# A change to a kernel

A Trainium2 kernel in raw Bass. Each change is traced through the code before it is run; then its result is given, and at the end why.

## The kernel

This version passes the check below. Parts that the changes do not touch are left out, as marked.

~~~python
import concourse.bass as bass
from concourse import mybir
import math
from contextlib import ExitStack
from dataclasses import dataclass
FP32 = mybir.dt.float32
FP32R = mybir.dt.float32r
BF16 = mybir.dt.bfloat16
U8 = mybir.dt.uint8
ALU = mybir.AluOpType
ACT = mybir.ActivationFunctionType
AX = mybir.AxisListType
P = 128
B, T, D = 8, 512, 256
TT = T // P
DC = D // P
H = 16
GH = 4
NG = H // GH
MLP = 4 * D
MC = MLP // P
# ... lines 22 to 24 left out
HD = 16
# ... lines 26 to 32 left out
NJ = 2
HB = P // NJ
DTL = NS
TAPS = 4
HID = (int(2 / 3 * 2 * D) + 63) // 64 * 64
HC = HID // P
MOD0, MOD1, MOD2, MOD3 = 0, 4 * DC, 10 * DC, 16 * DC
# ... lines 40 to 49 left out
    def at(self, name, n):
        return self.of[name], self.batch * self.each.get(name, 0) + n
# ... lines 52 to 101 left out
    def transpose(self, nc, pe, ident, c, to):
        if c == 0:
            pe.wait_ge(*self.S.at("xn", TT))
        for t in range(TT):
            last = nc.tensor.transpose(to[:, t * P:(t + 1) * P], self.xn[:, t, c * P:(c + 1) * P], ident[:, :])
        last.then_inc(self.S["hT_filled"], 1)
# ... lines 108 to 122 left out
        self.S, self.ident, self.half, self.eps = S, ident, half, eps
        self.st = sb("ln_stats", [P, 2, TT, 6], FP32)
        self.mv = sb("ln_mean_var", [P, 2, TT, 2], FP32)
        self.ve = sb("ln_var_eps", [P, 2, TT], FP32)
        self.rs = sb("ln_rstd", [P, 2, TT], FP32)
        self.xn = sb("ln_xn", [P, TT, D], FP32)
# ... lines 129 to 132 left out
        S = self.S
# ... lines 134 to 139 left out
        S = self.S
# ... lines 141 to 147 left out
        S = self.S
# ... lines 149 to 152 left out
        nc.gpsimd.tensor_tensor(self.rs[:, n, :], self.ve[:, n, :], self.half[:, :], ALU.pow).then_inc(S["rstd"], 1)
    def tensor(self, nc, pe, n, banks):
        S = self.S
# ... lines 156 to 162 left out
        S = self.S
# ... lines 164 to 169 left out
        self.norm, self.x, self.mod, self.hT = norm, consts["x"], consts["mod"], hT
        self.mod0, self.n_mod, self.scale, self.shift = mod0, n_mod, scale, shift
        self.cur = sb("cur_ahead", [P, n_mod], FP32)
# ... lines 173 to 205 left out
        self.S, self.mod, self.columns = S, mod, columns
        self.rows = sb("gate_rows", [P, len(columns), D], FP32)
        self.dram = nc.dram_tensor(f"{tag}_gates_dram", (B, len(columns), D), FP32, kind="Internal").ap()
    def columns_out(self, sp):
        for k, column in enumerate(self.columns):
            for c in range(DC):
                sp.dma_start(self.dram[:, k, c * P:(c + 1) * P].rearrange("b p -> p b"),
                             self.mod[:, :, column + c],
                             allow_slow_non_contiguous=True).then_inc(self.S["gate_out"], 16)
# ... lines 215 to 220 left out
def residual(nc, dve, S, banks, bias, gate, tmp, x_b, n, filled):
    steps = (bias is not None) + (gate is not None) + 1
    for k in range(2):
        done = 2 * steps * n + steps * k
        dve.wait_ge(*S.at(filled, k + 1))
        y = banks[k] if len(banks[k].shape) == 3 else banks[k].rearrange("p (t n) -> p t n", t=2)
        over = lambda row: row.unsqueeze(1).broadcast_to([P, 2, D])
        rows = [(row, op) for row, op in ((bias, ALU.add), (gate, ALU.mult)) if row is not None]
        for n_row, (row, op) in enumerate(rows):
            nc.vector.tensor_tensor(tmp[:, k, :, :], tmp[:, k, :, :] if n_row else y, over(row), op)\
                .then_inc(S["res"], 1)
            dve.wait_ge(*S.at("res", done + n_row + 1))
        x = x_b[:, 2 * k:2 * k + 2, :]
        nc.vector.tensor_tensor(x, x, tmp[:, k, :, :], ALU.add).then_inc(S["res"], 1)
    dve.wait_ge(*S.at("res", 2 * steps * (n + 1)))
AHEAD_AT = 5
def mlp_tensor(nc, pe, S, banks, hT, w1, w2, g, norm, ahead=None):
# ... lines 238 to 264 left out
class Modulation:
    FIRST, REST = range(0, MOD1), range(MOD1, MODS)
    def __init__(self, nc, consts, io, sb, banks):
        self.nc, self.io, self.c = nc, io, consts
        self.mod, self.ident, self.ones = consts["mod"], consts["ident"], consts["ones"]
        self.w = sb("mod_w", [P, DC, MODS * P], FP32)
        self.bias = sb("mod_bias", [P, MODS], FP32)
# ... lines 272 to 284 left out
        cols = slice((self.FIRST, self.REST)[n].start * P, (self.FIRST, self.REST)[n].stop * P)
# ... lines 286 to 317 left out
    def silu(self, act):
# ... lines 319 to 369 left out
def narrow_attention_layer(nc, consts, io, tag, mod0, eps, masked, pool_of, regions):
    ident, ones, mod = consts["ident"], consts["ones"], consts["mod"]
# ... lines 372 to 375 left out
    if masked:
        scale1, shift1, gate1, scale2, shift2, gate2 = DC, 0, 2 * DC, 4 * DC, 3 * DC, 5 * DC
    else:
        scale1, shift1, gate1, scale2, shift2, gate2 = 0, DC, None, 2 * DC, 3 * DC, None
# ... lines 380 to 384 left out
    SLOTS = 3 * GH
# ... lines 386 to 391 left out
    RES_STEPS = 3 if gated else 2
# ... lines 393 to 398 left out
    if True:
# ... lines 400 to 402 left out
        w1 = sb("w1", [P, DC, MLP], FP32)
        w2 = sb("w2", [P, MC, D], FP32)
# ... lines 405 to 407 left out
        cur = sb("cur", [P, n_mod], FP32)
# ... lines 409 to 420 left out
        tmp = sb("res_tmp", [P, 2, 2, D], FP32)
        pm = sb("q_valid", [P, T], FP32) if masked else None
        scratch = nc.dram_tensor(f"{tag}_parts_dram", (DC, 2, P, SPLIT, T), BF16, kind="Internal").ap()
        psum = consts["psum"]
        bank = [psum[:, n, :] for n in range(8)]
# ... lines 426 to 434 left out
        S = Semaphores(pool_of, LN_SEMS + [
            "load", "ones", "ones_in", "zeroed", "late", "cur", "gate_out", "gate_rows", "qk_filled", "v_filled", "qk", "part1", "rest", "part2",
            "part3", "v", "parts_out0", "parts_out1", "parts_out2", "parts_out3", "stacks0", "stacks1", "valid_in",
            "mask_in", "max_filled", "max_taken", "maxT_filled", "max_part1", "max_part2", "max_rows", "st_filled",
            "exp", "av", "oT", "sum_filled", "rec", "rec_rep", "head_filled", "oT_norm", "y_filled", "res", "up_filled", "gelu",
            "down_filled", "mlp_out", "mlp_res"], {
# ... lines 441 to 449 left out
        norm = Norm(sb, S, ident, consts["half"], eps)
        hT, hT_mlp = sb("hT", [P, DC, T], FP32), sb("hT_mlp", [P, DC, T], FP32)
        ahead = NormAhead(norm, consts, sb, hT, mod0, n_mod, scale1, shift1)
        gates = Gates(nc, tag, sb, S, mod, [mod0 + gate1, mod0 + gate2]) if gated else None
# ... lines 454 to 460 left out
        def late_sync(sp):
            for to, of in ((w1, "w1"), (w2, "w2")):
                sp.dma_start(to[:, :, :], io[tag + of].rearrange("(c p) n -> p c n", p=P)).then_inc(S["late"], 16)
            for to, of in ((bo, "bo"), (b2, "b2")):
                sp.dma_start(to[:, :], io[tag + of].unsqueeze(0).broadcast_to([P, D])).then_inc(S["late"], 16)
            sp.dma_start(b1[:, :], io[tag + "b1"]).then_inc(S["late"], 16)
            if gated:
                gates.columns_out(sp)
            sp.wait_ge(*S.at("zeroed", 1))
            wo_v = io[tag + "wo"].rearrange("(g j d) n -> j d g n", j=GH, d=HD)
            for j in range(GH):
                sp.dma_start(wo[j * 2 * HD:j * 2 * HD + HD, :, :], wo_v[j]).then_inc(S["late"], 16)
# ... lines 473 to 654 left out
        first = First(
            S=S, load=load, sync=first_sync, rstd=lambda pool: norm.gpsimd(nc, pool, 0),
            stats=lambda dve: ahead.stats(nc, dve, 0, 0), scaled=lambda dve: ahead.scaled(nc, dve, 0, 0),
            xn=norm.xn, hT=hT, cur=ahead.cur, scale=scale1, shift=shift1,
# ... lines 659 to 725 left out
        def mlp_residual(pool, x_b):
            over = lambda row: row.unsqueeze(1).broadcast_to([P, 2, D])
            for k in range(2):
                done = RES_STEPS * k - 2 * RES_STEPS
                half, x_half = tmp[:, k, :, :], x_b[:, 2 * k:2 * k + 2, :]
                pool.wait_ge(*S.at("mlp_out", k - 1))
                nc.gpsimd.tensor_tensor(half, half, over(b2[:, :]), ALU.add).then_inc(S["mlp_res"], 1)
                pool.wait_ge(*S.at("mlp_res", done + 1))
                if gated:
                    nc.gpsimd.tensor_tensor(half, half, over(gates.rows[:, 1, :]), ALU.mult).then_inc(S["mlp_res"], 1)
                    pool.wait_ge(*S.at("mlp_res", done + 2))
                nc.gpsimd.tensor_tensor(x_half, x_half, half, ALU.add).then_inc(S["mlp_res"], 1)
        def sync_batch(sp, b, F):
            more, more2, x_b = about(b)
# ... lines 740 to 757 left out
        def gpsimd_batch(pool, b, F):
            more, more2, x_b = about(b)
# ... lines 760 to 774 left out
        def vector_batch(dve, b, F):
            more, more2, x_b = about(b)
# ... lines 777 to 794 left out
                    nc.vector.tensor_copy(cur[:, :], mod[:, b, mod0:mod0 + n_mod]).then_inc(S["cur"], 1)
# ... lines 796 to 852 left out
        def scalar_batch(act, b, F):
            more, more2, x_b = about(b)
# ... lines 855 to 857 left out
            for n in range(0, TILES, 2):
# ... lines 859 to 861 left out
                nc.scalar.activation(probs[:, n % SLOTS:n % SLOTS + 2, :], pair(n), ACT.Exp,
                                     scale=float(HD) ** -0.5).then_inc(S["exp"], 1)
# ... lines 864 to 882 left out
            for j in range(MC):
# ... lines 884 to 889 left out
                nc.scalar.activation(g[:, j, :], bank[UP_BANKS[j % 4]],
                                     ACT.Gelu_apprx_tanh if masked else ACT.Gelu,
                                     bias=b1[:, j:j + 1]).then_inc(S["gelu"], 1)
# ... lines 893 to 903 left out
        def tensor_batch(pe, b, F):
            more, more2, x_b = about(b)
            def slot_free(pe, slot):
                of = slot - len(LATE_RING)
                rows = sum(rows_slot(gg) < of for gg in range(1, NG))
# ... lines 909 to 949 left out
            def spread(gg):
# ... lines 951 to 953 left out
                for t in range(TT):
                    rows = rec_rep[:, gg, t, :, :].rearrange("p j r -> p (j r)")
# ... lines 956 to 1087 left out
def wide_attention_layer(nc, consts, io, tag, mod0, eps, pool_of, regions):
    ident, ones, mod, x = consts["ident"], consts["ones"], consts["mod"], consts["x"]
    shift1, scale1, gate1, shift2, scale2, gate2 = (k * DC for k in range(6))
    n_mod = 6 * DC
    PAIRS = H // 2
    UNITS = PAIRS * TT
# ... lines 1094 to 1096 left out
    SLOTS = 4
# ... lines 1098 to 1104 left out
    RES_STEPS = 3
    if True:
# ... lines 1107 to 1109 left out
        w1 = sb("w1", [P, DC, MLP], FP32)
        w2 = sb("w2", [P, MC, D], FP32)
        bo, b2 = (sb(n, [P, D], FP32) for n in ("bo", "b2"))
        b1 = sb("b1", [P, MC], FP32)
        cur = sb("cur", [P, n_mod], FP32)
# ... lines 1115 to 1121 left out
        tmp = sb("res_tmp", [P, 2, 2, D], FP32)
        psum = consts["psum"]
        bank = [psum[:, n, :] for n in range(8)]
        S = Semaphores(pool_of, LN_SEMS + [
            "load", "late", "cur", "gate_out", "gate_rows", "proj_filled", "proj", "st_filled", "neg_max", "exp", "rec",
            "normed", "tr_filled0", "tr_filled1", "probs_T0", "probs_T1", "av", "oT", "y_filled", "res", "up_filled",
            "gelu", "down_filled"], {
            "cur_ahead": 1, "stats": 2 * TT, "aggr": 2 * TT, "var_eps": 2, "rstd": 2, "xn": 2 * TT, "hT_filled": 2 * DC,
            "hT": 2 * DC, "cur": 1, "gate_rows": 16, "proj_filled": PROJ, "proj": PROJ,
# ... lines 1131 to 1133 left out
        norm = Norm(sb, S, ident, consts["half"], eps)
        hT, hT_mlp = sb("hT", [P, DC, T], FP32), sb("hT_mlp", [P, DC, T], FP32)
        ahead = NormAhead(norm, consts, sb, hT, mod0, n_mod, scale1, shift1)
        gates = Gates(nc, tag, sb, S, mod, [mod0 + gate1, mod0 + gate2])
# ... lines 1138 to 1143 left out
        def late_sync(sp):
            for to, of in ((wo, "wo"), (w1, "w1"), (w2, "w2")):
                sp.dma_start(to[:, :, :], io[tag + of].rearrange("(c p) n -> p c n", p=P)).then_inc(S["late"], 16)
            for to, of in ((bo, "bo"), (b2, "b2")):
                sp.dma_start(to[:, :], io[tag + of].unsqueeze(0).broadcast_to([P, D])).then_inc(S["late"], 16)
            sp.dma_start(b1[:, :], io[tag + "b1"]).then_inc(S["late"], 16)
        def project(pair, which, to):
            cols = slice(pair * P, (pair + 1) * P)
# ... lines 1152 to 1163 left out
        def projected(pair, which, of):
# ... lines 1165 to 1169 left out
            else:
                half = slice(pair % 2 * 2, pair % 2 * 2 + 2)
# ... lines 1172 to 1183 left out
        def exponential(u):
            for j in range(2):
                nc.scalar.activation(probs[:, u % SLOTS, j, :], bank[QK + 2 * (u % 2) + j], ACT.Exp,
                                     bias=neg_max[:, u % SLOTS, j:j + 1],
# ... lines 1188 to 1225 left out
        first = First(
            S=S, load=load, sync=nothing, rstd=lambda pool: norm.gpsimd(nc, pool, 0),
            stats=lambda dve: ahead.stats(nc, dve, 0, 0), scaled=lambda dve: ahead.scaled(nc, dve, 0, 0),
            xn=norm.xn, hT=hT, cur=ahead.cur, scale=scale1, shift=shift1, gpsimd=first_gpsimd,
# ... lines 1230 to 1236 left out
        def sync_batch(sp, b, F):
            more, n_mlp, x_b = about(b)
# ... lines 1239 to 1241 left out
            if S.batch:
                sp.wait_ge(*S.at("res", 0))
# ... lines 1244 to 1249 left out
        def gpsimd_batch(pool, b, F):
            more, n_mlp, x_b = about(b)
# ... lines 1252 to 1263 left out
            if F:
                pool.wait_ge(*S.at("oT", PAIRS))
                pool.wait_ge(*S.at("rstd", n_mlp + 1))
                F.gpsimd(pool)
                F.gpsimd_second(pool)
        def vector_batch(dve, b, F):
            more, n_mlp, x_b = about(b)
            nc.vector.tensor_copy(cur[:, :], mod[:, bass.ds(b, 1), mod0:mod0 + n_mod]
                                  .rearrange("p b m -> p (b m)")).then_inc(S["cur"], 1)
# ... lines 1273 to 1299 left out
            dve.wait_ge(*S.at("gate_rows", 16))
# ... lines 1301 to 1316 left out
        def scalar_batch(act, b, F):
            more, n_mlp, x_b = about(b)
# ... lines 1319 to 1327 left out
            for u in range(UNITS):
# ... lines 1329 to 1341 left out
                if u in AHEAD_AT_UNIT and more:
                    c = AHEAD_AT_UNIT.index(u)
                    act.wait_ge(*S.at("cur_ahead", 1))
                    act.wait_ge(*S.at("hT_filled", c + 1))
                    nc.scalar.activation(hT[:, c, :], bank[PROJ_BANK], ACT.Identity,
                                         bias=ahead.cur[:, shift1 + c:shift1 + c + 1],
                                         scale=ahead.cur[:, scale1 + c:scale1 + c + 1]).then_inc(S["hT"], 1)
# ... lines 1349 to 1355 left out
            act.wait_ge(*S.at("cur", 1))
# ... lines 1357 to 1361 left out
            for j in range(MC):
                if j == 1 and F:
                    F.scalar_gelu(act)
                act.wait_ge(*S.at("up_filled", j + 1))
                nc.scalar.activation(g[:, j, :], bank[UP_BANKS[j % 4]], ACT.Gelu,
                                     bias=b1[:, j:j + 1]).then_inc(S["gelu"], 1)
# ... lines 1368 to 1374 left out
        def tensor_batch(pe, b, F):
            more, n_mlp, x_b = about(b)
# ... lines 1377 to 1411 left out
            def project_ahead(u):
# ... lines 1413 to 1415 left out
                elif S.batch:
                    pe.wait_ge(*S.at("res", 1 - RES_STEPS))
                project(pair_of(m), m % 3, bank[PROJ_BANK])
            def rows_ahead(u):
# ... lines 1420 to 1426 left out
                if u in AHEAD_AT_UNIT and more:
                    c = AHEAD_AT_UNIT.index(u)
                    if c == 0:
                        pe.wait_ge(*S.at("proj", IN_LOOP))
                        pe.wait_ge(*S.at("xn", TT))
# ... lines 1432 to 1436 left out
                    last.then_inc(S["hT_filled"], 1)
# ... lines 1438 to 1467 left out
            for t in range(TT):
                last = project_out(t, range(PAIRS - 1, PAIRS))
                if t % 2:
                    last.then_inc(S["y_filled"], 1)
# ... lines 1472 to 1486 left out
            for j in range(MC):
# ... lines 1488 to 1492 left out
                last.then_inc(S["up_filled"], 1)
                if j == LEAD_AT_UP and more:
                    pe.wait_ge(*S.at("proj", IN_LOOP + 2))
                    pe.wait_ge(*S.at("res", 2 * 3))
# ... lines 1497 to 1508 left out
            for t in range(TT):
                for j in range(MC):
                    last = nc.tensor.matmul(bank[6 + t // 2][:, (t % 2) * D:(t % 2 + 1) * D],
                                            g[:, j, t * P:(t + 1) * P], w2[:, j, :],
                                            start=(j == 0), stop=(j == MC - 1))
                    if t % 2 and j == MC - 1:
                        last.then_inc(S["down_filled"], 1)
# ... lines 1516 to 1520 left out
        def body(following):
            for part in (range(JOINED), range(JOINED, B)):
                F = following if part.stop == B else None
# ... lines 1524 to 1543 left out
                            scalar_batch(act, b, F)
                    @block.tensor
                    def _(pe):
                        for b in part:
                            S.batch = b - part.start
                            tensor_batch(pe, b, F)
# ... lines 1550 to 1556 stand in the diff
    PAD = TAPS - 1
    GROUPS = NS // NJ
    UNITS = 2 * GROUPS * IC
    OPS = TT * NJ
    DECAYS, HS, HCS, CS = 3, 3, 4, 4
    PAIRS_AHEAD = 6
    RES_STEPS = 2
    ADDED_AT = tuple(range(4 * IC, 8 * IC, IC))
# ... lines 1565 to 1571 stand in the diff
    CUR_AFTER = UNITS // 4
    SKEW = 2
    ROWS = DTL + 2 * NS
    dt_rows = (slice(0, DTL), slice(2 * NS, 2 * NS + DTL))
    c_rows = (slice(DTL, DTL + NS), slice(0, NS))
    b_rows = (slice(DTL + NS, DTL + 2 * NS), slice(NS, 2 * NS))
    x_cols = (slice(0, ROWS), slice(DTL, DTL + ROWS))
    half = lambda k: slice(HB * k, HB * (k + 1))
# ... lines 1580 to 1582 left out
    if True:
        sb = Arena(nc, tag, regions)
# ... lines 1585 to 1588 left out
        w1, w2 = sb("w1", [P, DC, HID], FP32), sb("w2", [P, DC, HID], FP32)
        w3 = sb("w3", [P, HC, D], FP32)
# ... lines 1591 to 1594 left out
        cur = sb("cur", [P, n_mod], FP32)
# ... lines 1596 to 1602 left out
        S = Semaphores(pool_of, LN_SEMS + [
            "zeroed", "load", "load_a", "a_neg", "gather", "late", "cur", "gate_out", "gate_rows", "pads", "in_filled", "in_taken", "tap0", "taps", "xs",
            "dc_filled", "dc", "bT_filled", "bT", "c_out", "dt_filled", "dt", "y_first", "y_init", "dtx",
            "dtxT_filled", "dtxT", "zero", "c_rep", "dtxB", "dtxB_pool", "decay", "bx_filled", "scan",
            "hc", "hc_last", "norm_bias", "mlp_add", "y_sum", "y_added", "gated", "y_filled", "res", "up_filled", "silu", "prod",
            "down_filled"], {
            "cur_ahead": 1, "stats": 2 * TT, "aggr": 2 * TT, "var_eps": 2, "rstd": 2, "xn": 2 * TT, "hT_filled": 2 * DC,
# ... lines 1610 to 1619 left out
        psum = consts["psum"]
        bank = [psum[:, n, :] for n in range(8)]
# ... lines 1622 to 1629 left out
        norm = Norm(sb, S, ident, consts["half"], eps)
        hT = sb("hT", [P, DC, T], FP32)
        ahead = NormAhead(norm, consts, sb, hT, mod0, n_mod, scale1, shift1)
        dc = sb("dt_and_c", [ROWS, 2, T], FP32)
        gates = Gates(nc, tag, sb, S, mod, [mod0 + gate1, mod0 + gate2])
        hT_mlp = sb("hT_mlp", [P, DC, T], FP32)
        tmp = sb("res_tmp", [P, 2, 2, D], FP32)
        hid = sb("hid", [P, HC, T], FP32)
# ... lines 1638 to 1645 left out
        hc = sb("hc", [P, HCS, 2, T], FP32)
        mlp_tmp = hc[:, HCS - 1, :, :].rearrange("p s (t n) -> p s t n", n=D)
# ... lines 1648 to 1662 left out
        def late_sync(sp):
            for to, of in ((wout, "wout"), (w1, "w1"), (w2, "w2"), (w3, "w3")):
                sp.dma_start(to[:, :, :], io[tag + of].rearrange("(c p) n -> p c n", p=P)).then_inc(S["late"], 16)
        def gather_columns(dve):
            for k in range(2):
                nc.vector.tensor_copy(gather[half(k), :], ident[half(k), half(k)]).then_inc(S["gather"], 1)
        def negative_a(act):
# ... lines 1670 to 1672 left out
            nc.scalar.activation(a_neg[:, :, :, :], a_neg[:, :, :, :], ACT.Copy, scale=-1.0).then_inc(S["a_neg"], 1)
            act.wait_ge(*S.at("a_neg", 2))
        def scale_pair(q):
            k, c = q // IC, q % IC
            w, g, _ = split(k * IC)
            for op in (2 * c, 2 * c + 1)[0:NJ - pool_ops(k) if c == IC - 1 else NJ]:
                t, j = op // NJ, op % NJ
                nc.scalar.activation(dtx_B[:, (k + 1) % 2, t, :, j, :],
                                     dtx_T[:, w, t, :].rearrange("p (b d) -> p b d", d=HB), ACT.Copy,
                                     scale=b_T[:, w, t, NJ * g + j:NJ * g + j + 1]).then_inc(S["dtxB"], 1)
        def scale_last(k, ops):
            w, g, _ = split(k * IC)
            t = TT - 1
            for j in ops:
                nc.gpsimd.tensor_scalar(dtx_B[:, (k + 1) % 2, t, :, j, :],
                                        dtx_T[:, w, t, :].rearrange("p (b d) -> p b d", d=HB),
                                        b_T[:, w, t, NJ * g + j:NJ * g + j + 1], 1.0,
                                        ALU.mult, ALU.mult).then_inc(S["dtxB_pool"], 1)
        def decay_unit(i):
            w, g, c = split(i)
            for s in range(2):
                nc.scalar.activation(decay[:, i % DECAYS, s, 1:T], dt_rep[:, w, c, s, 1:T], ACT.Exp,
                                     scale=a_neg[:, g, c, s:s + 1]).then_inc(S["decay"], 1)
        def c_of(i):
            return c_rep[:, i // IC % CS, :].unsqueeze(1).broadcast_to([P, 2, T])
        def fill_bx(i):
            k, c = i // IC, i % IC
            for s in range(2):
                for t in range(TT):
                    last = nc.tensor.transpose(
                        bx_psum(i)[:, s, t * P:(t + 1) * P],
                        dtx_B[:, (k + 1) % 2, t, 2 * c + s, :, :].rearrange("p j d -> p (j d)"), ident[:, :])
            last.then_inc(S["bx_filled"], 1)
        def between_sync(sp):
# ... lines 1707 to 1709 left out
            for c in range(IC):
                sp.wait_ge(*S.at("dt", c + 1))
                for s in range(2):
                    for j in range(NJ):
                        sp.dma_start(dt_rep[half(j), :, c, s, :], dt_all[half(s), c, :, :]).then_inc(s_dt_rep[c], 16)
            sp.wait_ge(*S.at("c_out", 32))
        def pads(pool):
# ... lines 1717 to 1723 stand in the diff
            if end:
                norm.gpsimd(nc, pool, 1 if begin else 0)
            if begin:
                pool.wait_ge(*S.at("taps", 2 * (TAPS - 1) * IC))
                nc.gpsimd.memset(decay[:, :, :, 0:1], 0.0).then_inc(S["zero"], 1)
# ... lines 1729 to 1733 left out
        def convolve(dve):
            dve.wait_ge(*S.at("pads", 2))
            for c in range(IC):
                for j in range(1, TAPS):
                    for w in range(2):
# ... lines 1739 to 1743 left out
                        nc.vector.scalar_tensor_tensor(xs[:, c, w, :], src, cw[:, c, j:j + 1], xs[:, c, w, :],
                                                       ALU.mult, ALU.add).then_inc(S["taps"], 1)
        def between_vector(dve, x_end, nxt, gate):
            end, begin = x_end is not None, nxt < B
            if end:
                for c in range(IC):
# ... lines 1750 to 1755 stand in the diff
                nc.vector.scalar_tensor_tensor(y[:, c, :], xs[:, c, 1, ::-1], dp[:, c:c + 1], y[:, c, :],
                                               ALU.mult, ALU.add).then_inc(S["y_init"], 1)
            if end:
                dve.wait_ge(*S.at("gate_rows", 16))
                residual(nc, dve, S, [psum[:, 4, :], psum[:, 5, :]], None, gates.rows[:, 0, :], tmp, x_end, 0,
                         "y_filled")
                norm.stats(nc, dve, x_end, 1 if begin else 0)
# ... lines 1763 to 1765 left out
            if end:
                norm.scaled(nc, dve, x_end, 1 if begin else 0)
            if begin:
                for c in range(IC // 2, IC):
                    y_init(c)
                for c in range(IC):
                    dve.wait_ge(*S.at("dt", c + 1))
                    dve.wait_ge(*S.at("y_init", c + 1))
                    nc.vector.tensor_tensor(xs[:, c, :, :], dt_all[:, c, :, :], xs[:, c, :, :],
                                            ALU.mult).then_inc(S["dtx"], 1)
            if end:
                for j in range(HC):
# ... lines 1778 to 1785 stand in the diff
                act.wait_ge(*S.at("in_filled", c + 1))
                nc.scalar.activation(xp[:, c, PAD:PAD + T], bank[banks[c]], ACT.Copy).then_inc(S["in_taken"], 1)
                act.wait_ge(*S.at("in_taken", c + 1))
                for w in range(2):
                    src = xp[:, c, 0:T] if w == 0 else xp[:, c, T + 2 * PAD - 1:2 * PAD - 1:-1]
                    nc.scalar.activation(xs[:, c, w, :], src, ACT.Identity, bias=cb[:, c:c + 1],
                                         scale=cw[:, c, 0:1]).then_inc(S["tap0"], 1)
        def between_scalar(act, end, begin, nxt):
            if begin and end:
                act.wait_ge(*S.at("cur_ahead", 1))
                ahead.scalar(nc, act, 0, bank[0:DC])
                act.wait_ge(*S.at("cur", 1))
                act.wait_ge(*S.at("hc", UNITS - 1))
# ... lines 1799 to 1807 stand in the diff
            def silu_x(c):
                for w in range(2):
                    act.wait_ge(*S.at("taps", 2 * ((TAPS - 1) * c + TAPS - 2) + w + 1))
                    nc.scalar.activation(xs[:, c, w, :], xs[:, c, w, :], ACT.Silu).then_inc(S["xs"], 1)
            def y_first(c):
                act.wait_ge(*S.at("xs", 2 * (c + 1)))
                if end:
                    act.wait_ge(*S.at("gated", c + 1))
                nc.scalar.activation(y[:, c, :], xs[:, c, 0, :], ACT.Copy,
                                     scale=dp[:, c:c + 1]).then_inc(S["y_first"], 1)
            def softplus(c):
                act.wait_ge(*S.at("dt_filled", c + 1))
                nc.scalar.activation(dt_all[:, c, :, :], dt_banks(c), ACT.Softplus, bias=dtb[:, c:c + 1])\
# ... lines 1821 to 1827 left out
            def silu_up(j):
                act.wait_ge(*S.at("up_filled", j + 1))
                nc.scalar.activation(hid[:, j, :], bank[UP_BANKS[j][0]], ACT.Silu).then_inc(S["silu"], 1)
# ... lines 1831 to 1866 left out
            if end:
                for j in range(1, HC):
# ... lines 1869 to 1882 left out
        def between_tensor(pe, end, begin):
            if end:
                pe.wait_ge(*S.at("gated", IC))
                for t in range(TT):
                    for c in range(IC):
                        last = nc.tensor.matmul(bank[4 + t // 2][:, (t % 2) * D:(t % 2 + 1) * D],
                                                sz[:, c, t * P:(t + 1) * P], wout[:, c, :],
# ... lines 1890 to 1895 stand in the diff
                    last = nc.tensor.matmul(bank[DC_BANKS[w]][0:ROWS, :], xpw[:, c, x_cols[w]], xs[:, c, w, :],
                                            start=(c == 0), stop=(c == IC - 1))
                    if c == IC - 1:
                        last.then_inc(S["dc_filled"], 1)
            def project_dt(c):
# ... lines 1901 to 1905 left out
                if c == 2 and end:
                    pe.wait_ge(*S.at("res", 2 * 2))
# ... lines 1908 to 1913 left out
            def fill_dtx_T(c):
# ... lines 1915 to 1917 left out
                for w in range(2):
                    if c:
                        pe.wait_ge(*S.at("dtxT", 2 * (c - 1) + w + 1))
                    for t in range(TT):
                        last = nc.tensor.transpose(bank[w][:, t * P:(t + 1) * P], xs[:, c, w, t * P:(t + 1) * P],
                                                   ident[:, :])
# ... lines 1924 to 1929 left out
            def project_up(j):
# ... lines 1931 to 1938 left out
                last.then_inc(S["up_filled"], 1)
# ... lines 1940 to 1966 left out
            if end:
# ... lines 1968 to 1971 left out
                pe.wait_ge(*S.at("prod", HC))
                if begin:
                    first_fill(1)
                for t in range(TT):
                    for j in range(HC):
                        last = nc.tensor.matmul(bank[6 + t // 2][:, (t % 2) * D:(t % 2 + 1) * D],
                                                hid[:, j, t * P:(t + 1) * P], w3[:, j, :],
                                                start=(j == 0), stop=(j == HC - 1))
                    if t % 2:
                        last.then_inc(S["down_filled"], 1)
# ... lines 1982 to 2002 left out
        first = First(
            S=S, load=load, sync=first_sync, rstd=lambda pool: norm.gpsimd(nc, pool, 0),
            stats=lambda dve: ahead.stats(nc, dve, 0, 0), scaled=lambda dve: ahead.scaled(nc, dve, 0, 0),
            xn=norm.xn, hT=hT, cur=ahead.cur, scale=scale1, shift=shift1,
            gpsimd_begin=zero_gpsimd, gpsimd_heads=pads, gpsimd=lambda pool: between_gpsimd(pool, False, True),
            tensor_project=first_tensor_project, tensor_end=lambda pe: between_tensor(pe, False, True),
            vector_down=convolve, vector_end=first_vector_end,
# ... lines 2010 to 2017 stand in the diff
                sp.wait_ge(*S.at("dtxT_filled", 0))
            for k in range(UNITS // IC):
# ... lines 2020 to 2040 stand in the diff
                k = i // IC + 1
                if i % IC == (1 if k == 1 else 0) and k < UNITS // IC:
                    if k >= 2:
                        pool.wait_ge(*S.at("bx_filled", IC * (k - 1) - FILLED))
                    elif S.batch:
                        pool.wait_ge(*S.at("down_filled", 0))
# ... lines 2047 to 2054 left out
                if i in (HCS - 2, HCS - 1) and S.batch:
                    k = i - (HCS - 2)
                    x_half = x[:, b - 1, 2 * k:2 * k + 2, :]
                    pool.wait_ge(*S.at("res", k - 1))
                    nc.gpsimd.tensor_tensor(x_half, x_half, mlp_tmp[:, k, :, :], ALU.add).then_inc(S["mlp_add"], 1)
# ... lines 2060 to 2063 left out
                nc.gpsimd.tensor_tensor(hc[:, i % HCS, :, :], h[:, i % HS, :, :], c_of(i),
                                        ALU.mult).then_inc(S["hc"], 1)
                if i == STATS_AFTER and begin:
                    pool.wait_ge(*S.at("aggr", TT))
                    nc.gpsimd.tensor_scalar(mid_ve[:, :], mid_mv[:, :, 1], eps, None, ALU.add).then_inc(S["var_eps"], 1)
                    pool.wait_ge(*S.at("var_eps", 1))
                    nc.gpsimd.tensor_tensor(mid_rs[:, :], mid_ve[:, :], consts["half"][:, :],
                                            ALU.pow).then_inc(S["rstd"], 1)
                if i == BIAS_AFTER and begin:
                    pool.wait_ge(*S.at("rstd", 1))
                    nc.gpsimd.tensor_scalar(mid_ve[:, :], mid_mv[:, :, 0], -1.0, None, ALU.mult)\
                        .then_inc(S["norm_bias"], 1)
                    pool.wait_ge(*S.at("norm_bias", 1))
                    nc.gpsimd.tensor_tensor(mid_bias[:, :], mid_ve[:, :], mid_rs[:, :], ALU.mult)\
                        .then_inc(S["norm_bias"], 1)
                if i == CUR_AFTER:
                    nc.gpsimd.tensor_copy(cur[:, :], mod[:, b, mod0:mod0 + n_mod]).then_inc(S["cur"], 1)
# ... lines 2081 to 2084 left out
        def vector_batch(dve, b):
            begin, x_of_b = about(b)
            def scan_unit(i):
# ... lines 2088 to 2093 left out
                if i >= HS:
                    dve.wait_ge(*S.at("hc", i - HS + 1))
                both = lambda part: part.rearrange("p s t -> p (s t)")
                nc.vector.tensor_tensor_scan(both(h[:, i % HS, :, :]), both(decay[:, i % DECAYS, :, :]),
                                             both(bx_psum(i)), 0.0, ALU.mult, ALU.add).then_inc(S["scan"], 1)
            def gate(c):
                dve.wait_ge(*S.at("y_sum", UNITS - IC + c + 1))
                nc.vector.tensor_tensor(sz[:, c, :], y_psum[:, c, :], sz[:, c, :], ALU.mult).then_inc(S["gated"], 1)
            for i in range(UNITS):
                scan_unit(i)
                w, g, c = split(i)
                if i in RESIDUAL_AFTER and S.batch:
                    k = RESIDUAL_AFTER.index(i)
                    dve.wait_ge(s_dt_rep[IC - 1], dt_rep_of(b))
                    dve.wait_ge(*S.at("down_filled", k - 1))
                    nc.vector.tensor_tensor(mlp_tmp[:, k, :, :], bank[6 + k].rearrange("p (t n) -> p t n", t=2),
                                            gates.rows[:, 1, :].unsqueeze(1).broadcast_to([P, 2, D]),
                                            ALU.mult).then_inc(S["res"], 1)
                if i == STATS_AFTER and begin:
                    for t in range(TT):
                        nc.vector.bn_stats(mid_st[:, t, :], x[:, b + 1, t, :]).then_inc(S["stats"], 1)
                    dve.wait_ge(*S.at("stats", TT))
                    for t in range(TT):
                        nc.vector.bn_aggr(mid_mv[:, t, :], mid_st[:, t, :]).then_inc(S["aggr"], 1)
                if i == UNITS - 1:
# ... lines 2119 to 2121 left out
                    nc.vector.tensor_tensor(hc[:, i % HCS, :, :], h[:, i % HS, :, :], c_of(i),
                                            ALU.mult).then_inc(S["hc_last"], 1)
            between_vector(dve, x_of_b, b + 1, gate)
        def scalar_batch(act, b):
            begin, x_of_b = about(b)
            def scales(q):
# ... lines 2128 to 2130 left out
                if k == 1 and c == 2 and S.batch:
                    act.wait_ge(*S.at("down_filled", 0))
# ... lines 2133 to 2141 left out
            for i in range(UNITS):
# ... lines 2143 to 2146 left out
                if i == SCALED_AFTER and begin:
                    act.wait_ge(*S.at("norm_bias", 2))
                    act.wait_ge(*S.at("bx_filled", UNITS - IC - FILLED))
                    for t in range(TT):
                        nc.scalar.activation(norm.xn[:, t, :], x[:, b + 1, t, :], ACT.Identity,
                                             bias=mid_bias[:, t:t + 1], scale=mid_rs[:, t:t + 1]).then_inc(S["xn"], 1)
            between_scalar(act, True, begin, b + 1)
        def tensor_batch(pe, b):
# ... lines 2155 to 2163 left out
            def y_sum(i):
                w, g, c = split(i)
                if i in (IC - 2, IC - 1) and S.batch:
                    pe.wait_ge(*S.at("res", i - (IC - 1)))
                if i == UNITS - 1:
                    pe.wait_ge(*S.at("hc_last", 1))
                else:
                    pe.wait_ge(*S.at("hc", i + 1))
# ... lines 2172 to 2176 left out
            def y_add(c):
                if S.batch:
                    pe.wait_ge(*S.at("y_init", c + 1 - IC))
                nc.tensor.matmul(y_psum[:, c, :], ident[:, :], y[:, c, :], start=False, stop=False)                    .then_inc(S["y_added"], 1)
# ... lines 2181 to 2273 left out
BODY_SEMS = 60
# ... lines 2275 to 2288 left out
REGIONS2 = [
# ... lines 2290 to 2298 left out
    (213472, 219648, "ln_stats ln_mean_var ln_var_eps ln_rstd cur gate_diag gate_rows b2 b1 rec"),
    (219648, 227840, "qk"),
]
REGIONS3 = [
    (51744, 81440, "silu_z y w1 w2 w3 wout"),
# ... lines 2304 to 2310 left out
    (159424, 180128, "dtx_T b_T gate_rows a_neg gather dtb dp cur mid_stats mid_mean_var mid_var_eps mid_rstd mid_bias"),
    (180128, 196512, "hc"),
    (180128, 196512, "dt"),
    (196544, 229312, "dtx_B"),
    (196544, 212928, "hT_mlp res_tmp hid"),
# ... lines 2316 to 2319 left out
def program(nc, io, out):
    for name, dt, rows in (("valid", FP32, B), ("valid16", BF16, B), ("bar16", BF16, B), ("ones16", BF16, 1)):
        io[name] = nc.dram_tensor(f"{name}_dram", (rows, T), dt, kind="Internal").ap()
    with ExitStack() as ctx:
        sb = lambda n, s, d: ctx.enter_context(nc.sbuf_tensor(n, s, d))
        consts = {"x": sb("x_sb", [P, B, TT, D], FP32), "ident": sb("ident", [P, P], FP32),
                  "ones": sb("ones", [P, P], FP32), "mod": sb("mod", [P, B, MODS], FP32),
                  "half": sb("minus_half", [P, TT], FP32)}
        pools = [[ctx.enter_context(nc.semaphore(f"body{k}_{n}")) for n in range(BODY_SEMS)] for k in range(2)]
        consts["all_sems"] = range(pools[0][0].num, pools[1][-1].num + 1)
        consts["psum"] = ctx.enter_context(nc.psum_tensor("psum", [P, 8, T], FP32))
        first0, alone0, body0 = narrow_attention_layer(nc, consts, io, "l0_", MOD0, 1e-5, False, pools[0], REGIONS0)
        first1, body1 = wide_attention_layer(nc, consts, io, "l1_", MOD1, 1e-5, pools[1], REGIONS1)
        first2, alone2, body2 = narrow_attention_layer(nc, consts, io, "l2_", MOD2, 1e-6, True, pools[0], REGIONS2)
# ... lines 2334 to 2340 stand in the diff
        body1(first2)
        body2(first3)
        body3()
# ... lines 2344 to 2351 stand in the diff
    from concourse.bass_utils import run_bass_kernel_spmd
    nc = bacc.Bacc("TRN2", target_bir_lowering=False, num_devices=1)
    given = {k: np.asarray(v) for k, v in inputs.items()}
    arrays, io = {}, {}
    for name, lay in _INPUTS.items():
        a = np.ascontiguousarray(lay(given))
        arrays[f"in_{name}"] = a
        io[name] = nc.dram_tensor(f"in_{name}", a.shape, mybir.dt.from_np(a.dtype), kind="ExternalInput").ap()
    out = nc.dram_tensor("out_x", (B, T, D), FP32, kind="ExternalOutput").ap()
# ... lines 2361 to 2363 left out
~~~

## The check

Each version is built for the chip and then run in the instruction-level simulator with its race detector on. The run must end, and the outputs must be finite and agree with the reference within bounds. A version can fail by a data race, a semaphore race, a deadlock, NaN or inf, wrong values, a read of memory that it has not written, or a refusal by the build. The simulator fills memory that was never written with NaN and refuses most reads of bytes that still belong to an earlier tile.

## Change 1, to the kernel above

~~~diff
--- before.py
+++ after.py
@@ -1550,7 +1550,7 @@
                 S.batch = 0
                 nc.all_engine_barrier(sems_to_clear=consts["all_sems"] if F else S.range)
         return first, body
-def mamba_layer(nc, consts, io, tag, mod0, eps, store, pool_of, regions):
+def mamba_layer(nc, consts, io, tag, mod0, eps, store, store_half, pool_of, regions):
     ident, ones, mod, x = consts["ident"], consts["ones"], consts["mod"], consts["x"]
     shift1, scale1, gate1, shift2, scale2, gate2 = (k * DC for k in range(6))
     n_mod = 6 * DC
@@ -1565,7 +1565,7 @@
     pool_ops = lambda k: 1 + k % 2
     scaled = lambda groups: sum(OPS - pool_ops(k % GROUPS) for k in range(1, groups + 1))
     pool_scaled = lambda groups: sum(pool_ops(k % GROUPS) for k in range(1, groups + 1))
-    RESIDUAL_AFTER, STORE_AT = (1, 2), 3
+    RESIDUAL_AFTER, STORE_AT, ROWS_FIRST_AT = (1, 2), 3, 10
     FILLED = 2
     DECAYED = DECAYS - 1
     STATS_AFTER, BIAS_AFTER, COLUMNS_AFTER, SCALED_AFTER = UNITS // 2, UNITS // 2 + 4, UNITS - 4, UNITS - 4
@@ -1717,7 +1717,102 @@
             nc.gpsimd.memset(xp[:, :, 0:PAD], 0.0).then_inc(S["pads"], 1)
             pool.wait_ge(*S.at("pads", 1))
             nc.gpsimd.memset(xp[:, :, PAD + T:], 0.0).then_inc(S["pads"], 1)
+        rows = lambda k: slice(2 * k, 2 * k + 2)
+        cols = lambda k: slice(2 * k * P, (2 * k + 2) * P)
+        TAIL_UP = ((2, 3), (6, 7), (4, 5))
+        def tail_gpsimd(pool):
+            for k in range(2):
+                pool.wait_ge(*S.at("aggr", 2 * (k + 1)))
+                nc.gpsimd.tensor_scalar(norm.ve[:, 0, rows(k)], norm.mv[:, 0, rows(k), 1], eps, None, ALU.add)\
+                    .then_inc(S["var_eps"], 1)
+                pool.wait_ge(*S.at("var_eps", k + 1))
+                nc.gpsimd.tensor_tensor(norm.rs[:, 0, rows(k)], norm.ve[:, 0, rows(k)], consts["half"][:, rows(k)],
+                                        ALU.pow).then_inc(S["rstd"], 1)
+        def tail_vector(dve, x_end):
+            dve.wait_ge(*S.at("gate_rows", 16))
+            for k in range(2):
+                dve.wait_ge(*S.at("y_filled", k + 1))
+                nc.vector.tensor_tensor(tmp[:, k, :, :], bank[4 + k].rearrange("p (t n) -> p t n", t=2),
+                                        gates.rows[:, 0, :].unsqueeze(1).broadcast_to([P, 2, D]),
+                                        ALU.mult).then_inc(S["res"], 1)
+                dve.wait_ge(*S.at("res", RES_STEPS * k + 1))
+                nc.vector.tensor_tensor(x_end[:, rows(k), :], x_end[:, rows(k), :], tmp[:, k, :, :],
+                                        ALU.add).then_inc(S["res"], 1)
+                dve.wait_ge(*S.at("res", RES_STEPS * (k + 1)))
+                for t in (2 * k, 2 * k + 1):
+                    nc.vector.bn_stats(norm.st[:, 0, t, :], x_end[:, t, :]).then_inc(S["stats"], 1)
+                dve.wait_ge(*S.at("stats", 2 * (k + 1)))
+                for t in (2 * k, 2 * k + 1):
+                    nc.vector.bn_aggr(norm.mv[:, 0, t, :], norm.st[:, 0, t, :]).then_inc(S["aggr"], 1)
+                dve.wait_ge(*S.at("rstd", k + 1))
+                dve.wait_ge(*S.at("hT_filled", 0))
+                for t in (2 * k, 2 * k + 1):
+                    nc.vector.tensor_scalar(norm.xn[:, t, :], x_end[:, t, :], norm.mv[:, 0, t, 0:1],
+                                            norm.rs[:, 0, t:t + 1], ALU.subtract, ALU.mult).then_inc(S["xn"], 1)
+            for k in range(2):
+                for j in range(HC):
+                    dve.wait_ge(*S.at("silu", HC * k + j + 1))
+                    nc.vector.tensor_tensor(hid[:, j, cols(k)], hid[:, j, cols(k)], bank[TAIL_UP[j][1]][:, cols(k)],
+                                            ALU.mult).then_inc(S["prod"], 1)
+            residual(nc, dve, S, bank[0:2], None, gates.rows[:, 1, :], mlp_tmp, x_end, 1, "down_filled")
+        def tail_scalar(act):
+            act.wait_ge(*S.at("cur", 1))
+            act.wait_ge(*S.at("hc", UNITS - 1))
+            act.wait_ge(*S.at("hc_last", 1))
+            def take_rows(k):
+                for c in range(DC):
+                    act.wait_ge(*S.at("hT_filled", DC * k + c + 1))
+                    nc.scalar.activation(hT_mlp[:, c, cols(k)], bank[c][:, cols(k)], ACT.Identity,
+                                         bias=cur[:, shift2 + c:shift2 + c + 1],
+                                         scale=cur[:, scale2 + c:scale2 + c + 1]).then_inc(S["hT"], 1)
+            def silu_half(k, j):
+                act.wait_ge(*S.at("up_filled", HC * k + j + 1))
+                nc.scalar.activation(hid[:, j, cols(k)], bank[TAIL_UP[j][0]][:, cols(k)],
+                                     ACT.Silu).then_inc(S["silu"], 1)
+            take_rows(0)
+            silu_half(0, 0)
+            silu_half(0, 1)
+            take_rows(1)
+            silu_half(0, 2)
+            for j in range(HC):
+                silu_half(1, j)
+        def tail_tensor(pe):
+            def transpose_rows(k):
+                pe.wait_ge(*S.at("xn", 2 * (k + 1)))
+                for c in range(DC):
+                    for t in (2 * k, 2 * k + 1):
+                        last = nc.tensor.transpose(bank[c][:, t * P:(t + 1) * P], norm.xn[:, t, c * P:(c + 1) * P],
+                                                   ident[:, :])
+                    last.then_inc(S["hT_filled"], 1)
+            def up_half(k, j):
+                if j == 0:
+                    pe.wait_ge(*S.at("hT", DC * (k + 1)))
+                if j == 2:
+                    pe.wait_ge(*S.at("res", RES_STEPS + 1))
+                for to, w in zip(TAIL_UP[j], (w1, w2)):
+                    for c in range(DC):
+                        last = nc.tensor.matmul(bank[to][:, cols(k)], w[:, c, j * P:(j + 1) * P], hT_mlp[:, c, cols(k)],
+                                                start=(c == 0), stop=(c == DC - 1))
+                last.then_inc(S["up_filled"], 1)
+            transpose_rows(0)
+            up_half(0, 0)
+            up_half(0, 1)
+            transpose_rows(1)
+            up_half(0, 2)
+            for j in range(HC):
+                up_half(1, j)
+            for k in range(2):
+                pe.wait_ge(*S.at("prod", HC * (k + 1)))
+                for t in (2 * k, 2 * k + 1):
+                    for j in range(HC):
+                        last = nc.tensor.matmul(bank[k][:, (t % 2) * D:(t % 2 + 1) * D],
+                                                hid[:, j, t * P:(t + 1) * P], w3[:, j, :],
+                                                start=(j == 0), stop=(j == HC - 1))
+                last.then_inc(S["down_filled"], 1)
         def between_gpsimd(pool, end, begin):
+            if not begin:
+                tail_gpsimd(pool)
+                return
             if begin and end:
                 pool.wait_ge(*S.at("scan", UNITS))
                 pads(pool)
@@ -1750,6 +1845,9 @@
                     gate(c)
             if begin and end:
                 convolve(dve)
+            if not begin:
+                tail_vector(dve, x_end)
+                return
             def y_init(c):
                 dve.wait_ge(*S.at("y_first", c + 1))
                 dve.wait_ge(*S.at("xs", 2 * (c + 1)))
@@ -1778,8 +1876,6 @@
                     dve.wait_ge(*S.at("silu", j + 1))
                     nc.vector.tensor_tensor(hid[:, j, :], hid[:, j, :], bank[UP_BANKS[j][1]],
                                             ALU.mult).then_inc(S["prod"], 1)
-                if not begin:
-                    mlp_residual(dve, x_end)
         def take_x(act, banks):
             act.wait_ge(*S.at("pads", 2))
             for c in range(IC):
@@ -1799,9 +1895,8 @@
                 act.wait_ge(*S.at("hc_last", 1))
                 take_x(act, IN_BANKS)
             elif end:
-                act.wait_ge(*S.at("cur", 1))
-                act.wait_ge(*S.at("hc", UNITS - 1))
-                act.wait_ge(*S.at("hc_last", 1))
+                tail_scalar(act)
+                return
             def silu_z(c):
                 act.wait_ge(*S.at("in_filled", IC + c + 1))
                 nc.scalar.activation(sz[:, c, :], bank[IN_BANKS[c]], ACT.Silu).then_inc(S["in_taken"], 1)
@@ -1890,6 +1985,9 @@
                                                 start=(c == 0), stop=(c == IC - 1))
                     if t % 2:
                         last.then_inc(S["y_filled"], 1)
+            if not begin:
+                tail_tensor(pe)
+                return
             def project_x(c):
                 pe.wait_ge(*S.at("xs", 2 * (c + 1)))
                 for w in range(2):
@@ -2010,8 +2108,6 @@
             scalar_heads=lambda act: take_x(act, FIRST_BANKS), scalar_end=first_scalar_end)
         def about(b):
             return b + 1 < B, x[:, b, :, :]
-        def mlp_residual(dve, x_b):
-            residual(nc, dve, S, bank[6:8], None, gates.rows[:, 1, :], mlp_tmp, x_b, 1, "down_filled")
         def sync_batch(sp, b):
             begin, x_of_b = about(b)
             if S.batch:
@@ -2020,21 +2116,25 @@
                 if k == STORE_AT and b:
                     sp.wait_ge(*S.at("mlp_add", 0))
                     store(sp, b - 1)
-                if k == STORE_AT:
+                if k == (STORE_AT if b else ROWS_FIRST_AT):
                     gates.rows_in(sp, b)
                 w, g, _ = split(k * IC)
-                if k == 2 and b == 0:
-                    late_sync(sp)
-                    gates.columns_out(sp)
                 if k >= CS:
                     sp.wait_ge(*S.at("hc", IC * (k - CS + 1)))
                 for j in range(NJ):
                     sp.dma_start(c_rep[half(j), k % CS, :],
                                  c_dram[w, NJ * g + j, :].unsqueeze(0).broadcast_to([HB, T]))\
                         .then_inc(S["c_rep"], 16)
+                if k == CS - 1 and b == 0:
+                    late_sync(sp)
+                    gates.columns_out(sp)
                 sp.wait_ge(*S.at("c_rep", 16 * NJ * (k + 1)))
             if begin:
                 between_sync(sp)
+            else:
+                for k in range(2):
+                    sp.wait_ge(*S.at("res", 2 * RES_STEPS + RES_STEPS * (k + 1)))
+                    store_half(sp, b, k)
         def gpsimd_batch(pool, b):
             begin, x_of_b = about(b)
             for i in range(UNITS - 1):
@@ -2334,7 +2434,10 @@
         s_out = nc.alloc_semaphore("out")
         def store(sp, b):
             sp.dma_start(out[b].rearrange("(t p) d -> p t d", p=P), consts["x"][:, b, :, :]).then_inc(s_out, 16)
-        first3, body3 = mamba_layer(nc, consts, io, "l3_", MOD3, 1e-5, store, pools[1], REGIONS3)
+        def store_half(sp, b, k):
+            sp.dma_start(out[b].rearrange("(t p) d -> p t d", p=P)[:, 2 * k:2 * k + 2, :],
+                         consts["x"][:, b, 2 * k:2 * k + 2, :]).then_inc(s_out, 16)
+        first3, body3 = mamba_layer(nc, consts, io, "l3_", MOD3, 1e-5, store, store_half, pools[1], REGIONS3)
         setup = Modulation(nc, consts, io, Arena(nc, "in", REGIONS_SETUP), (consts["psum"][:, 2, :], consts["psum"][:, 5, :]))
         alone0(setup)
         body0(first1)
@@ -2344,8 +2447,7 @@
         with nc.Block() as block:
             @block.sync
             def _(sp):
-                store(sp, B - 1)
-                sp.wait_ge(s_out, 16 * B)
+                sp.wait_ge(s_out, 16 * (B + 1))
 def kernel(**inputs):
     import numpy as np
     import concourse.bacc as bacc
~~~

### Trace

1. The diff in order.
   - `mamba_layer` gains `store_half`, and `ROWS_FIRST_AT = 10` is added.
   - New `tail_gpsimd` uses `norm.ve`/`norm.rs` index 0 in halves, with `aggr`, `var_eps` and `rstd`.
   - New `tail_vector` uses banks 4, 5, `tmp`, `x_end`, `norm.st/mv/xn`, `hid`, the second bank of each `TAIL_UP` pair, then `residual` on banks 0 and 1.
   - New `tail_scalar` uses `hT_mlp`, `hid`, banks 0, 1 and 2, 6, 4. New `tail_tensor` uses banks 0 to 7 in half-bank columns.
   - The four `between_*` functions return early into these when `not begin`. `mlp_residual` is removed.
   - In `sync_batch`, `rows_in` of batch 0 moves to k = 10, `late_sync` and `columns_out` move to k = CS-1 = 3 behind the `c_rep` DMAs, and half stores close the last batch.
   - The final block waits for `16 * (B + 1)`.

2. Sync queue. IC is not printed; D = 256 with an expansion of two gives 4, so `ADDED_AT` is 16, 20, 24, 28. With NS = 32, k runs to 31, so k = 10 is reached once; the NS line is left out. For b = 0, k = 3 issues `columns_out`, and k = 10 then calls `rows_in`, so the producer precedes the consumer on SP. The first printed user of `gates.rows` is `dve.wait_ge(*S.at("gate_rows", 16))` at the end of the batch. Later batches keep k = 3.

3. Output count. `store(sp, b - 1)` runs for b = 1..7, giving seven stores; two halves make nine. 16 * 9 = 144 equals `16 * (B + 1)`. The slice `[:, 2k:2k+2, :]` matches `x[:, b, 2k:2k+2, :]`.

4. `res` values in the last batch, as offsets. The mid-batch multiplies end at 0, as `S.at("res", k - 1)` implies. Tail: mult0 = 1, add0 = 2, mult1 = 3, add1 = 4. The second `residual` with n = 1, steps = 2 has done = 4 + 2k: mult 5, add 6, mult 7, add 8. SP waits 4 + 2(k+1) = 6 and 8. VectorE is strict FIFO, so 6 includes the add of half 0. This agrees.

5. Norm semaphores. `aggr` reaches 2 then 4, `var_eps` and `rstd` 1 then 2, `xn` 2 then 4. Pool's half 0 waits `aggr` 2 and writes `rs`; DVE waits `rstd` k+1 before reading it. `norm.xn` is overwritten only after `hT_filled` offset 0, the end of the previous batch's transposes. The VectorE operands start on the same partitions, and GpSimd touches SBUF only, so both are legal.

6. Order of `up_filled`: HID is (341 + 63) // 64 * 64 = 384, so HC = 3. PE issues (0,0), (0,1), (0,2), (1,0), (1,1), (1,2), giving 1..6; ACT waits HC*k + j + 1 in the same order, and DVE likewise on `silu`. Deadlock question: `take_rows(1)` needs `hT_filled` 4, that needs `xn` 4, and DVE makes those before any product. PE's `up_half(0,2)` needs `res` 3, also earlier. No cycle.

7. Does anything still read banks 2, 3, 6, 7 when the tail writes them? `pe.wait_ge(*S.at("gated", IC))` precedes the projection, and `gated` follows every scan on DVE and every `y_sum`. Banks 4 and 5 go to `up_half(0,2)` after `res` 3, that is after mult1 read bank 5.

8. Banks 0 and 1. `transpose_rows(1)` follows `up_half(0,0)`, whose wait is `hT` 2, so ACT has left both banks. The down matmuls into them follow `up_half(1,0)`, which waits `hT` 4. These accesses are ordered even at bank level.

9. Removed code. `mlp_residual` waited `down_filled` through `residual`; `tail_vector` calls the same function on `bank[0:2]`, whose down matmuls raise `down_filled` once per k. Weights: seven earlier batches still pass through the old PE path, whose `late` wait is among left-out lines.

10. SBUF shared bytes. `hT_mlp`, `res_tmp` and `hid` share the region of `dtx_B`; PE's transposes read it before the scans, and `tmp` is written after `y_filled`. `mlp_tmp` is `hc` slot 3, read by `y_sum` before `gated`. Nothing new is exposed.

11. Banks 2, 3, 6, 7, 4, 5 in the second half: is PE kept off a bank while half 0 is being read? `up_half(1, 0)` writes `bank[2][:, 256:512]` and `bank[3][:, 256:512]`. Its only new wait is `hT` 4. ACT order is `silu_half(0,0)`, `silu_half(0,1)`, `take_rows(1)`, so ACT's reads of banks 2 and 6 are behind that wait.

12. The DVE side: `prod(0,0)` reads `bank[3][:, 0:256]` after the last `xn` instruction. `hT` 4 is raised by ACT from transposes that need `xn` 4; it says nothing about the product, which comes after the `xn` increments. PE first waits on `prod` at the down projection, after all of `up_half(1, j)`. So the write of bank 3 and the read of bank 3 have no order. Bank 7, `up_half(1,1)` against `prod(0,1)`, is the same.

13. Banks 4 and 5: `up_half(1,2)` waits only `res` 3, long satisfied. `silu_half(0,2)` reads bank 4 after `take_rows(1)`, and `prod(0,2)` reads bank 5; neither is waited for by PE. Both pairs are unordered.

14. Columns are disjoint, 0..255 against 256..511, so no byte is shared. The Trainium skill's PSUM page says that disjoint columns of one bank and quadrant still collide between two engines, and that guarding must go by bank and quadrant. By time the pairs are probably apart: `prod(0,0)` starts right after `xn`, while PE must first transpose and ACT run two activations. That is timing, not an order.

15. Weighing. Counts, deadlock, output stores and SBUF reuse close. The remaining fault is the PE write of a half bank beside DVE and ACT reads of the other half, without a semaphore. A detector that orders by bank meets it; one that compares bytes or actual times would not. The forecast is a PSUM bank race first, with `bank[3]` the earliest pair, and with real doubt because no bytes overlap.

Verdict before the run: it fails with a data race (chance of passing: 46 in 100).

### Result

The version failed with a data race.

~~~text
PsumBankConflict: PSUM bank conflict (core 0): PE WRITE(psum) and the earlier DVE READ(psum) both use PSUM bank 3, partitions 0-31, and nothing orders them: the earlier instruction is DVE instruction #4701 and engine PE is only synchronized with DVE instructions through #4700.
Prior Instruction I-37742 : DVE TensorTensor wait:S[body1_52]>=22 out=[dt.float32@l3__hid_182_set:[[1536, 128], [1, 256]]] in=[dt.float32@l3__hid_182_set:[[1536, 128], [1, 256]], dt.float32@psum_set+1536:[[4096, 128], [1, 256]]] op=AluOpType.mult  update:S[body1_53]++1
Current Instruction I-57619 :  PE Matmult out=[dt.float32@psum_set+1792:[[4096, 128], [1, 256]]] in=[dt.float32@l3__hT_mlp_180_set+256:[[1024, 128], [1, 256]], dt.float32@l3__w2_152_set:[[768, 128], [1, 128]]] start_tensor_calc=True stop_tensor_calc=False tile_size=(128, 128) tile_position=(0, 0) 
~~~

## Trying a fix

Step 12 found this pair. The current PE write, byte offset 1792, is `up_half(1, 0)` on `bank[3]`, columns 256 to 511. The prior DVE read, offset 1536, is the first half-0 product; its wait for 22 is `silu` at 3 * 7 + 1. Step 13 covers banks 4 and 5.

~~~diff
--- before.py
+++ after.py
@@ -1788,4 +1788,6 @@
                 if j == 0:
                     pe.wait_ge(*S.at("hT", DC * (k + 1)))
+                if k:
+                    pe.wait_ge(*S.at("prod", j + 1))
                 if j == 2:
                     pe.wait_ge(*S.at("res", RES_STEPS + 1))
~~~

`prod` at j + 1 follows DVE's read of the pair's second bank, and that product waited for `silu`, hence ACT's read of the first. All three pairs close. No cycle arises: the half-0 products need only half-0 fills and `transpose_rows(1)`, all earlier on PE. Counts and space stay unchanged. The remaining risk is a second fault that the first one hid, such as shared SBUF bytes or a left-out wait touched by the moved DMAs. Chance of passing: 86 in 100.

The patched version passed the check.

The run confirms that the patched version passes; it was not run on a chip. The patch cures the fault and gives up the overlap of `up_half(1, j)` with the half-0 reads of its own pair. One wait for `prod` 3 before the `up_half(1, j)` loop would also do, with more order. "byte offset 1792" is wrong: 1792 and 1536 count FP32 elements. The pairs were not tested separately.

## Why change 1 failed

The rule is in the Trainium skill's PSUM page: accesses by two engines to one bank and quadrant need an order even at disjoint columns. Before the change, each product read its bank over the whole width, and no second half-width fill came back to that bank while it was being read.

On a chip, overlapping accesses raise `PSUM_COLLISION` and spoil data by that page; whether they overlap here was not run.

The trace in hindsight. Steps 11 and 12 decided it, and step 14 supplied the bank rule. The result settles step 15's doubt: the checker reports disjoint columns of one bank when no order exists. Steps 12 and 13 also named bank 7 and banks 4 and 5; no message names these, and the patched version orders them through `prod` 2 and 3. Step 2 assumed IC = 4 and NS = 32 from left-out lines, and step 9 rested on a left-out `late` wait; step 14's remark on timing was a guess.

To carry over. When a change splits a PSUM bank's work into column halves, check that the write of the second half is ordered, directly or through a chain of waits, with every other engine's access to the first half in the same bank and quadrant, and not only with its own inputs.
